# A change to a kernel

A Trainium2 kernel in raw Bass. Each change is traced through the code before it is run; then its result is given, and at the end why.

## The inputs

From the reference program:

~~~python
kernel_name = 'mk_adj_preln_d4_adj_r2_1f9b5d'
~~~

The reference program's inputs, by name, type and shape:

~~~text
x: float32 [16, 512, 256]
adj: float32 [16, 512, 512]
nodemask: bool [16, 512]
L0_gnn_W1: float32 [512, 256]
L0_gnn_b1: float32 [512]
L0_gnn_gamma: float32 [512]
L0_gnn_beta: float32 [512]
L0_gnn_W2: float32 [256, 512]
L0_gnn_b2: float32 [256]
L1_gnn_W_qkv: float32 [256, 1536]
L1_gnn_W_out: float32 [512, 256]
L1_gnn_b_out: float32 [256]
L2_gnn_w: float32 [256, 256]
L2_gnn_a: float32 [256]
L3_gnn_W: float32 [256, 512]
~~~

## The kernel

This version passes the check below. Parts that the changes do not touch are left out, as marked.

~~~python
from contextlib import ExitStack
import concourse.bass as bass
from concourse import mybir
F32 = mybir.dt.float32
F16 = mybir.dt.float16
U8 = mybir.dt.uint8
ALU = mybir.AluOpType
ACT = mybir.ActivationFunctionType
AX_X = mybir.AxisListType.X
P = 128
BATCHES = 16
NODES = 512
NT = NODES // P
D = 256
FD = D // P
DH = 512
HD = DH // P
HEADS = 8
DIM_HEAD = 64
PAIRS = HEADS // 2
EPS_LN = 1e-5
EPS_DEG = 1e-6
MIX = 0.33
TANH_RANGE = 8.0
LEAK = 0.1
MASKED = 1e30
TINY = 1.2e-38
BANKS = 3
def front_tasks():
    t4 = range(NT)
    tasks = [("load_adj",), ("mask",), ("hmat",), ("ln0",)]
    tasks += [("ht", t) for t in t4]
    tasks += [("dn",), ("h0",)]
    tasks += [("gexp", t) for t in t4]
    tasks += [("m", t) for t in t4]
    tasks += [("u", f) for f in range(FD)]
    tasks += [("w1", t) for t in t4]
    tasks += [("ln1",), ("pad",), ("ln1_apply",)]
    tasks += [("gt", h) for h in range(HD)]
    tasks += [("z", t) for t in t4]
    tasks += [("m2", t) for t in t4]
    tasks += [("x1", t) for t in t4]
    tasks += [("ln2",), ("pad",), ("h1",)]
    tasks += [("h1t", f) for f in range(FD)]
    for p in range(PAIRS):
        tasks += [("qk", p, 0), ("qk", p, 1), ("stack", p)]
    return [("F",) + t for t in tasks]
def back_tasks():
    t4 = range(NT)
    tasks = [("deg",)]
    tasks += [("at", t) for t in t4]
    tasks += [("lnb2",), ("pad",), ("h2",), ("sb",)]
    tasks += [("h2t", f) for f in range(FD)]
    tasks += [("y", t) for t in t4]
    tasks += [("pair_exp", t) for t in t4]
    tasks += [("pad",), ("pad",)]
    tasks += [("o2", t) for t in t4]
    tasks += [("lnb3",), ("pad",), ("h3",)]
    tasks += [("h3t", f) for f in range(FD)]
    tasks += [("zp", t) for t in t4]
    tasks += [("agg", t) for t in t4]
    tasks += [("store",)]
    return [("B",) + t for t in tasks]
def attention_ticks():
    tiles = HEADS * NT
    ticks = []
    for g in range(tiles + 3):
        tick = []
        if g < tiles:
            tick.append(("A", "score", g))
        if 1 <= g <= tiles:
            tick.append(("A", "norm", g - 1))
        if 2 <= g <= tiles + 1:
            tick.append(("A", "turn", g - 2))
        if g >= 3 and (g - 3) % NT == NT - 1:
            tick.append(("A", "pv", (g - 3) // NT))
        ticks.append(tick)
    return ticks
def spread(a, b):
    out, i, j = [], 0, 0
    while i < len(a) or j < len(b):
        if j >= len(b) or (i < len(a) and i * len(b) <= j * len(a)):
            out.append(a[i])
            i += 1
        else:
            out.append(b[j])
            j += 1
    return out
def body_order(with_front, with_back):
    head = [("A", "v", t) for t in range(NT)]
    if with_back:
        head += [("B", "load_adj")] + [("B", "wo", t) for t in range(NT)]
    if with_front:
        head += [("F", "load_x")]
    rest = spread(front_tasks() if with_front else [], back_tasks() if with_back else [])
    ticks = attention_ticks()
    order, done = list(head), 0
    for n, tick in enumerate(ticks):
        order += tick
        upto = len(rest) * (n + 1) // len(ticks)
        order += rest[done:upto]
        done = upto
    return order
BANK_USES = {"ht", "dn", "m", "u", "w1", "gt", "z", "m2", "x1", "h1t", "qk", "v",
             "wo", "at", "sb", "h2t", "y", "o2", "h3t", "zp", "agg"}
class Batch:
    def __init__(self, turn, offset):
        self.turn, self.offset = turn, offset
    def exists(self):
        return not isinstance(self.turn, int) or 2 * self.turn + self.offset >= 0
    def before(self, n=1):
        return Batch(self.turn, self.offset - n)
    @property
    def index(self):
        return self.turn * 2 + self.offset
    @property
    def slot(self):
        return self.offset % 2
    def nth(self, per, k):
        return self.turn * (2 * per) + (self.offset * per + k)
def parts(fori):
    yield {"F": Batch(0, 0)}, [("F", "load_x")] + front_tasks()
    yield {"F": Batch(0, 1), "A": Batch(0, 0)}, body_order(True, False)
    with fori(0, (BATCHES - 2) // 2) as turn:
        for k in (1, 2):
            yield ({"F": Batch(turn, k + 1), "A": Batch(turn, k), "B": Batch(turn, k - 1)},
                   body_order(True, True))
    yield {"A": Batch(0, BATCHES - 1), "B": Batch(0, BATCHES - 2)}, body_order(False, True)
    yield {"B": Batch(0, BATCHES - 1)}, ([("B", "load_adj")] + [("B", "wo", t) for t in range(NT)]
                                         + back_tasks())
def walk(fori, handlers, start_part=None):
    for batches, order in parts(fori):
        if start_part:
            start_part(batches, order)
        for n, (stage, name, *where) in enumerate(order):
            if name != "pad" and (stage, name) in handlers:
                handlers[stage, name](batches[stage], *where)
def gnn_kernel(nc, x, adj, nodemask, W1, b1, gamma, beta, W2, b2, Wqkv, Wout, bout, w, a, W3, out):
    with ExitStack() as ctx:
        def sb(name, shape, dt=F32):
            return ctx.enter_context(nc.sbuf_tensor(name, shape, dt))
        def sem(name):
            return ctx.enter_context(nc.semaphore(name))
        ident = sb("ident", [P, P])
        ident16 = sb("ident16", [P, P], F16)
        ones = sb("ones", [P, P])
        half_power = sb("half_power", [P, NT])
        eps_tile = sb("eps_tile", [P, NT])
        minus_one = sb("minus_one", [P, NT])
        w1t = sb("w1t", [P, FD, DH])
        w2t = sb("w2t", [P, HD, D])
        wqk = sb("wqk", [P, 2, FD, DH])
        wv = sb("wv", [P, FD, DH])
        wo = sb("wo", [P, PAIRS, D])
        wl2 = sb("wl2", [P, FD, D])
        w3t = sb("w3t", [P, FD, 2 * D])
        b1row = sb("b1row", [P, DH])
        b2row = sb("b2row", [P, D])
        boutrow = sb("boutrow", [P, D])
        warow = sb("warow", [P, D])
        gcol = sb("gcol", [P, HD])
        bcol = sb("bcol", [P, HD])
        wacol = sb("wacol", [P, FD])
        adjf = sb("adjf", [P, 2, NT, NODES])
        hmat = sb("hmat", [P, NT, NODES], F16)
        htm = sb("htm", [P, NT, NODES], F16)
        SPLIT = 2 * D + 2
        hz = sb("hz", [P, NT, SPLIT], F16)
        mm = sb("mm", [P, NT, 2, D], F16)
        colf = sb("colf", [P, FD, NODES])
        rbuf = sb("rbuf", [P, NT, DH])
        xs = sb("xs", [P, 2, NT, D])
# ... lines 173 to 183 left out
        binv = sb("binv", [P, NT])
# ... lines 185 to 213 left out
        bank = [ctx.enter_context(nc.psum_tensor(f"bank{i}", [P, 512], F32)) for i in range(BANKS)]
        psS = [ctx.enter_context(nc.psum_tensor(f"psS{i}", [P, 512], F32)) for i in range(2)]
        psT = [ctx.enter_context(nc.psum_tensor(f"psT{i}", [P, 512], F32)) for i in range(2)]
        psO = ctx.enter_context(nc.psum_tensor("psO", [P, 512], F32))
# ... lines 218 to 230 left out
        ready = {n: sem(f"{n}_ready") for n in sorted(BANK_USES | {"score", "turn", "pv"})}
        by_act = {n: sem(f"{n}_act") for n in ("ht", "m", "u", "gt", "z", "m2", "h1t", "qk", "v",
                                              "turn", "pv", "at", "sb", "h2t", "y", "h3t", "zp")}
        by_dve = {n: sem(f"{n}_dve") for n in ("dn", "m", "w1", "z", "m2", "x1", "qk", "v", "score",
                                              "turn", "pv", "wo", "o2", "agg")}
# ... lines 236 to 248 left out
        LNS = ("ln0", "ln1", "ln2", "lnb2", "lnb3")
# ... lines 250 to 275 left out
        def use_number(name, where):
            if name == "qk":
                return 2 * where[0] + where[1] + 1
            if name == "sb":
                return 4
            return (where[0] if where else 0) + 1
        sp_went = sem("sp_went")
        dve_went = sem("dve_went")
        current = {}
        def bank_uses(order):
            return [task for task in order if task[1] in BANK_USES]
        def note_part(batches, order):
            current["uses"] = bank_uses(order)
        def bank_of(b, name, *where):
            n = next(i for i, task in enumerate(current["uses"]) if task[1:] == (name,) + where)
            return bank[n % BANKS][:]
        block = ctx.enter_context(nc.Block())
        @block.sync
        def _(sp):
# ... lines 295 to 312 left out
            def load_adj(b):
# ... lines 314 to 320 left out
                elif b.before(1).exists():
# ... lines 322 to 324 left out
                    sp.sem_inc(sp_went, 1)
                sp.dma_start(adjf[:, b.slot], adj[b.index].rearrange("(t p) c -> p t c", p=P)).then_inc(adj_in, 16)
                sp.dma_start(wcol[:], adj[b.index, 0, :].rearrange("(t p) -> p t", p=P),
                             allow_slow_non_contiguous=True).then_inc(adj_in, 16)
                sp.dma_start(mcol8[:], nodemask[b.index].rearrange("(t p) -> p t", p=P),
                             allow_slow_non_contiguous=True).then_inc(mask_in, 16)
                sp.dma_start(mrow8[:], nodemask[b.index].partition_broadcast(P)).then_inc(mask_in, 16)
            def load_x(b):
                if b.before(2).exists():
                    sp.wait_ge(by_dve["wo"], b.before(2).nth(4, 4))
                    sp.sem_inc(sp_went, 1)
                sp.dma_start(xs[:, b.slot], x[b.index].rearrange("(t p) d -> p t d", p=P)).then_inc(x_in, 16)
            def stack(b, p):
                sp.wait_ge(by_act["qk"], b.nth(8, 2 * p + 2))
                sp.sem_inc(sp_went, 1)
                sp.wait_ge(by_dve["qk"], b.nth(8, 2 * p + 2))
                sp.sem_inc(sp_went, 1)
                if b.before().exists():
                    sp.wait_ge(ready["score"], b.before().nth(32, 8 * p + 8))
                    sp.sem_inc(sp_went, 1)
                for e in range(2):
# ... lines 346 to 351 left out
            def load_adjb(b):
                if b.before().exists():
                    sp.wait_ge(ready["agg"], b.before().nth(4, 4))
                    sp.sem_inc(sp_went, 1)
                sp.dma_start(adjb[:], adj[b.index].rearrange("(t p) c -> p t c", p=P)).then_inc(adjb_in, 16)
            def store(b):
                sp.wait_ge(by_dve["agg"], b.nth(4, 4))
                sp.sem_inc(sp_went, 1)
                sp.wait_ge(sum_done, b.nth(4, 4))
                sp.sem_inc(sp_went, 1)
                sp.dma_start(out[b.index].rearrange("(t p) d -> p t d", p=P), hb[:]).then_inc(out_stored, 16)
# ... lines 363 to 366 left out
        def _(pool):
# ... lines 368 to 378 left out
            def ln_scales(name, chain):
                def scales(b):
# ... lines 381 to 387 left out
                    pool.tensor_tensor(vpe[:, chain], moments[:, chain, :, 0], rstd[:, chain],
                                       ALU.mult).then_inc(ln_scale[name], 1)
                    pool.wait_ge(ln_scale[name], b.nth(4, 3))
                    pool.tensor_tensor(nmr[:, chain], vpe[:, chain], minus_one[:],
                                       ALU.mult).then_inc(ln_scale[name], 1)
                return scales
            def h0(b):
                pool.wait_ge(h0_done, b.nth(4, 4))
                pool.tensor_tensor(xs[:, b.slot], xs[:, b.slot], hrow[:], ALU.add).then_inc(xh_done, 1)
                pool.wait_ge(h0_high, b.nth(1, 1))
                pool.tensor_tensor(hz[:, :, D + 2:], hrow[:], hz[:, :, 0:D], ALU.subtract).then_inc(h0_low, 1)
                pool.wait_ge(xh_done, b.nth(2, 1))
                pool.tensor_tensor(xs[:, b.slot], xs[:, b.slot],
                                   b2row[:].unsqueeze(1).to_broadcast([P, NT, D]), ALU.add).then_inc(xh_done, 1)
            def gexp(b, t):
                tile = adjf[:, b.slot, t, :]
                pool.wait_ge(gexp_done, b.nth(4, t + 1))
                pool.wait_ge(hmat_done, b.nth(1, 1))
                pool.tensor_tensor(tile, tile, colf[:, t % 2, :], ALU.add).then_inc(gadd_done, 1)
                pool.wait_ge(gadd_done, b.nth(8, 2 * t + 1))
                pool.wait_ge(mask_done, b.nth(4, 4))
                pool.tensor_tensor(tile, tile, mrow[:], ALU.mult).then_inc(gadd_done, 1)
                pool.wait_ge(gadd_done, b.nth(8, 2 * t + 2))
                pool.tensor_tensor(tile, tile, mcol[:, t:t + 1].to_broadcast([P, NODES]),
                                   ALU.mult).then_inc(shared_done, 1)
            def h1(b):
                pool.wait_ge(h1_done, b.nth(4, 4))
                pool.tensor_tensor(xs[:, b.slot], xs[:, b.slot],
                                   boutrow[:].unsqueeze(1).to_broadcast([P, NT, D]), ALU.add).then_inc(xbias_done, 1)
            def pair_exp(b, t):
                pool.wait_ge(pexp_done, b.nth(4, t + 1))
                pool.wait_ge(by_act["at"], b.nth(4, t + 1))
                pool.tensor_tensor(th[:, t, :], th[:, t, :], adjb[:, t, :], ALU.mult).then_inc(pair_done, 1)
            walk(pool.Fori, {("F", "ln0"): ln_scales("ln0", 0), ("F", "h0"): h0, ("F", "gexp"): gexp,
                             ("F", "ln1"): ln_scales("ln1", 0), ("F", "ln2"): ln_scales("ln2", 0),
# ... lines 423 to 425 left out
        def _(act):
# ... lines 427 to 433 left out
            def ht(b, t):
                act.wait_ge(ready["ht"], b.nth(4, t + 1))
                act.activation(htm[:, t, :], bank_of(b, "ht", t).bitcast(F16)[:, 0:NODES], ACT.Copy)\
                    .then_inc(by_act["ht"], 1)
            def h0(b):
                act.wait_ge(ln_scale["ln0"], b.nth(4, 4))
                act.wait_ge(x_in, b.nth(16, 16))
                for t in range(NT):
                    act.activation(hrow[:, t, :], xs[:, b.slot, t, :], ACT.Relu, bias=nmr[:, 0, t:t + 1],
                                   scale=rstd[:, 0, t:t + 1]).then_inc(h0_done, 1)
            def gexp(b, t):
                act.wait_ge(adj_in, b.nth(32, 32))
                if t == 0 and b.before().exists():
                    act.wait_ge(ready["v"], b.before().nth(4, 4))
                if t >= 2:
                    act.wait_ge(gadd_done, b.nth(8, 2 * (t - 2) + 1))
                act.activation(colf[:, t % 2, :], adjf[:, b.slot, t, :], ACT.Exp, scale=-1.0).then_inc(gexp_done, 1)
            def m(b, t):
                act.wait_ge(binv_done, b.nth(8, 2 * t + 2))
                act.activation(mm[:, t, 0, :], bank_of(b, "m", t)[:, 0:D], ACT.Copy,
                               scale=binv[:, t:t + 1]).then_inc(by_act["m"], 1)
            def u(b, f):
                act.wait_ge(ready["u"], b.nth(2, f + 1))
                act.wait_ge(gadd_done, b.nth(8, 7))
                act.activation(colf[:, f, :], bank_of(b, "u", f), ACT.Copy).then_inc(by_act["u"], 1)
            def w1(b, t):
                act.wait_ge(by_dve["w1"], b.nth(4, t + 1))
                act.activation(rbuf[:, t, :], rbuf[:, t, :], ACT.Relu).then_inc(relu_done, 1)
            def ln1_apply(b):
                act.wait_ge(ln_scale["ln1"], b.nth(4, 4))
                for t in range(NT):
                    act.activation(rbuf[:, t, :], rbuf[:, t, :], ACT.Identity, bias=nmr[:, 0, t:t + 1],
                                   scale=rstd[:, 0, t:t + 1]).then_inc(g1_done, 1)
            def gt(b, h):
                act.wait_ge(ready["gt"], b.nth(4, h + 1))
                act.activation(rbuf[:, :, h * P:(h + 1) * P],
                               bank_of(b, "gt", h).rearrange("p (t n) -> p t n", t=NT), ACT.Identity,
                               bias=bcol[:, h:h + 1], scale=gcol[:, h:h + 1]).then_inc(by_act["gt"], 1)
            def z(b, t):
                act.wait_ge(ready["z"], b.nth(4, t + 1))
                act.activation(hz[:, t, 0:D], bank_of(b, "z", t)[:, 0:D], ACT.Copy).then_inc(by_act["z"], 1)
            def m2(b, t):
                act.wait_ge(ready["m2"], b.nth(4, t + 1))
                act.activation(mm[:, t, 0, :], bank_of(b, "m2", t)[:, 0:D], ACT.Copy,
                               scale=binv[:, t:t + 1]).then_inc(by_act["m2"], 1)
            def h1(b):
                act.wait_ge(ln_scale["ln2"], b.nth(4, 4))
                for t in range(NT):
                    act.activation(hrow[:, t, :], xs[:, b.slot, t, :], ACT.Relu, bias=nmr[:, 0, t:t + 1],
                                   scale=rstd[:, 0, t:t + 1]).then_inc(h1_done, 1)
            def h1t(b, f):
                act.wait_ge(ready["h1t"], b.nth(2, f + 1))
                act.activation(colf[:, f, :], bank_of(b, "h1t", f), ACT.Copy).then_inc(by_act["h1t"], 1)
            def qk(b, p, c):
                act.wait_ge(ready["qk"], b.nth(8, 2 * p + c + 1))
                if p >= 2:
                    act.wait_ge(stack_in[p - 2], b.nth(128, 128))
                elif b.before().exists():
                    act.wait_ge(stack_in[p + 2], b.before().nth(128, 128))
                act.activation(nat[:, p % 2, 2 * c, :], bank_of(b, "qk", p, c), ACT.Copy).then_inc(by_act["qk"], 1)
            def v(b, t):
                act.wait_ge(ready["v"], b.nth(4, t + 1))
                act.activation(vs[:, t, :, 0, :], bank_of(b, "v", t).rearrange("p (h d) -> p h d", h=HEADS),
                               ACT.Copy).then_inc(by_act["v"], 1)
            def score(b, g):
                act.wait_ge(nbias_done, b.nth(32, g + 1))
                if g >= NT:
                    act.wait_ge(attn_done, b.nth(32, g - NT + 1))
                elif b.before().exists():
                    act.wait_ge(attn_done, b.before().nth(32, 32 - NT + g + 1))
                act.activation(sm[:, g % NT, :], sm[:, g % NT, :], ACT.Exp, bias=nbias[:, g % NT:g % NT + 1],
                               scale=escale[:, b.slot, g % NT:g % NT + 1],
                               accum_out=esum[:, g % NT:g % NT + 1]).then_inc(exp_done, 1)
            def turn(b, g):
                act.wait_ge(ready["turn"], b.nth(32, g + 1))
                h, t = g // NT, g % NT
                if h >= 2:
                    act.wait_ge(ready["pv"], b.nth(8, h - 1))
                act.activation(pt[:, h % 2, 0, :, t * P:(t + 1) * P],
                               psT[g % 2][:].rearrange("p (j n) -> p j n", j=NT), ACT.Copy).then_inc(by_act["turn"], 1)
            def pv(b, h):
                act.wait_ge(ready["pv"], b.nth(8, h + 1))
                if h >= 1:
                    act.wait_ge(by_dve["pv"], b.nth(8, h))
                elif b.before().exists():
                    act.wait_ge(by_dve["pv"], b.before().nth(8, 8))
                act.activation(otmp[:], psO[DIM_HEAD:P, :], ACT.Copy).then_inc(by_act["pv"], 1)
            def at(b, t):
                act.wait_ge(ready["at"], b.nth(4, t + 1))
                act.wait_ge(deg_step, b.nth(3, 1))
                act.activation(adjb[:, t, :], bank_of(b, "at", t), ACT.Copy).then_inc(by_act["at"], 1)
            def h2(b):
                act.wait_ge(ln_scale["lnb2"], b.nth(4, 4))
                if b.before().exists():
                    act.wait_ge(out_stored, b.before().nth(16, 16))
                for t in range(NT):
                    act.activation(hb[:, t, :], xb[:, t, :], ACT.Relu, bias=nmr[:, 1, t:t + 1],
                                   scale=rstd[:, 1, t:t + 1]).then_inc(h2_done, 1)
            def sb_(b):
                act.wait_ge(ready["sb"], b.nth(1, 1))
                for j in range(NT):
                    act.activation(th[:, :, j * P:(j + 1) * P],
                                   bank_of(b, "sb").rearrange("p (t n) -> p t n", t=NT), ACT.Tanh,
                                   bias=sj8[:, j:j + 1], scale=1.0 / TANH_RANGE).then_inc(by_act["sb"], 1)
            def h2t(b, f):
                act.wait_ge(ready["h2t"], b.nth(2, f + 1))
                act.activation(hbt[:, f, :], bank_of(b, "h2t", f), ACT.Copy).then_inc(by_act["h2t"], 1)
            def y(b, t):
                act.wait_ge(ready["y"], b.nth(4, t + 1))
                if b.before().exists():
                    act.wait_ge(by_dve["agg"], b.before().nth(4, 4))
                act.activation(yz[:, t, 0:D], bank_of(b, "y", t)[:, 0:D], ACT.Copy).then_inc(by_act["y"], 1)
            def pair_exp(b, t):
                act.wait_ge(leaky_done, b.nth(4, t + 1))
                act.activation(th[:, t, :], th[:, t, :], ACT.Exp, scale=TANH_RANGE).then_inc(pexp_done, 1)
            def h3(b):
                act.wait_ge(ln_scale["lnb3"], b.nth(4, 4))
                act.wait_ge(sj_done, b.nth(5, 4))
                for t in range(NT):
                    act.activation(hb[:, t, :], xb[:, t, :], ACT.Relu, bias=nmr[:, 1, t:t + 1],
                                   scale=rstd[:, 1, t:t + 1]).then_inc(h3_done, 1)
            def h3t(b, f):
                act.wait_ge(ready["h3t"], b.nth(2, f + 1))
                act.activation(hbt[:, f, :], bank_of(b, "h3t", f), ACT.Copy).then_inc(by_act["h3t"], 1)
            def zp(b, t):
                act.wait_ge(ready["zp"], b.nth(4, t + 1))
                act.activation(yz[:, t, 0:D], bank_of(b, "zp", t)[:, 0:D], ACT.Copy).then_inc(by_act["zp"], 1)
                act.activation(hb[:, t, :], bank_of(b, "zp", t)[:, D:], ACT.Copy).then_inc(by_act["zp"], 1)
            walk(act.Fori, {
                ("F", "ht"): ht, ("F", "h0"): h0, ("F", "gexp"): gexp, ("F", "m"): m, ("F", "u"): u,
# ... lines 564 to 569 left out
        def _(dve):
# ... lines 571 to 576 left out
            for f in range(FD):
                dve.tensor_scalar(hb[:, f, 0:P], ident[:], wacol[:, f:f + 1], None, ALU.mult).then_inc(s_wa, 1)
            dve.wait_ge(s_wturn, FD + HD + 2 * FD + 1)
            dve.tensor_copy(warow[:], bank[2][:, 0:D]).then_inc(s_wready, 1)
            def mask(b):
                dve.wait_ge(mask_in, b.nth(32, 32))
                if b.before(2).exists():
                    dve.wait_ge(exp_done, b.before(2).nth(32, 32))
                dve.tensor_copy(mrow[:], mrow8[:]).then_inc(mask_done, 1)
                dve.tensor_copy(mcol[:], mcol8[:]).then_inc(mask_done, 1)
                dve.wait_ge(mask_done, b.nth(4, 2))
                dve.tensor_scalar(mbias[:, b.slot], mrow[:], 1.0, MASKED, ALU.subtract, ALU.mult).then_inc(mask_done, 1)
                dve.tensor_scalar(escale[:, b.slot], mcol[:], DIM_HEAD ** -0.5, None, ALU.mult).then_inc(mask_done, 1)
            def hmat_(b):
                dve.wait_ge(adj_in, b.nth(32, 32))
                dve.tensor_scalar(hmat[:], adjf[:, b.slot], 0.0, None, ALU.not_equal).then_inc(hmat_done, 1)
                dve.tensor_copy(wcol2[:, :, 0], wcol[:]).then_inc(wcol_done, 1)
                dve.wait_ge(wcol_done, b.nth(2, 1))
                dve.tensor_tensor(wcol2[:, :, 1], wcol[:], wcol2[:, :, 0], ALU.subtract).then_inc(wcol_done, 1)
            def norm(name, chain, source, arrived):
                def moments_of(b):
                    arrived(b)
                    for t in range(NT):
                        dve.bn_stats(stats[:, chain, t, :], source(b)[:, t, :]).then_inc(ln_stats[name], 1)
                    for t in range(NT):
                        dve.wait_ge(ln_stats[name], b.nth(4, t + 1))
                        dve.sem_inc(dve_went, 1)
                        dve.bn_aggr(moments[:, chain, t, :], stats[:, chain, t, :]).then_inc(ln_moments[name], 1)
                return moments_of
            def dn(b):
                dve.wait_ge(ready["dn"], b.nth(1, 1))
                dve.reduce_sum(dsum[:], bank_of(b, "dn")[:, 0:2 * NT].rearrange("p (t c) -> p t c", c=2), AX_X)\
                    .then_inc(by_dve["dn"], 1)
                dve.wait_ge(by_dve["dn"], b.nth(1, 1))
                dve.tensor_scalar(dpos[:], dsum[:], 0.0, None, ALU.is_gt).then_inc(dn_step, 1)
                dve.tensor_scalar(dinv[:], dsum[:], TINY, None, ALU.max).then_inc(dn_step, 1)
                dve.wait_ge(dn_step, b.nth(4, 2))
                dve.reciprocal(dinv[:], dinv[:]).then_inc(dn_step, 1)
                dve.wait_ge(dn_step, b.nth(4, 3))
                dve.tensor_tensor(dinv[:], dinv[:], dpos[:], ALU.mult).then_inc(dn_step, 1)
            def h0(b):
                dve.wait_ge(h0_done, b.nth(4, 4))
                dve.tensor_copy(hz[:, :, 0:D], hrow[:]).then_inc(h0_high, 1)
            def m(b, t):
                dve.wait_ge(ready["m"], b.nth(4, t + 1))
                dve.tensor_scalar(binv[:, t:t + 1], bank_of(b, "m", t)[:, D:D + 1], 1.0, None, ALU.max)\
                    .then_inc(binv_done, 1)
                dve.wait_ge(binv_done, b.nth(8, 2 * t + 1))
                dve.reciprocal(binv[:, t:t + 1], binv[:, t:t + 1]).then_inc(binv_done, 1)
                dve.wait_ge(by_act["m"], b.nth(4, t + 1))
                dve.scalar_tensor_tensor(mm[:, t, 1, :], bank_of(b, "m", t)[:, 0:D], binv[:, t:t + 1],
                                         mm[:, t, 0, :], ALU.mult, ALU.subtract).then_inc(by_dve["m"], 1)
            def w1(b, t):
                dve.wait_ge(ready["w1"], b.nth(4, t + 1))
                dve.wait_ge(dn_step, b.nth(4, 4))
                dve.scalar_tensor_tensor(rbuf[:, t, :], bank_of(b, "w1", t), dinv[:, t:t + 1], b1row[:],
                                         ALU.mult, ALU.add).then_inc(by_dve["w1"], 1)
            def z(b, t):
                dve.wait_ge(by_act["z"], b.nth(4, t + 1))
                dve.tensor_tensor(hz[:, t, D + 2:], bank_of(b, "z", t)[:, 0:D], hz[:, t, 0:D], ALU.subtract)\
                    .then_inc(by_dve["z"], 1)
            def m2(b, t):
                dve.wait_ge(by_act["m2"], b.nth(4, t + 1))
                dve.scalar_tensor_tensor(mm[:, t, 1, :], bank_of(b, "m2", t)[:, 0:D], binv[:, t:t + 1],
                                         mm[:, t, 0, :], ALU.mult, ALU.subtract).then_inc(by_dve["m2"], 1)
            def x1(b, t):
                dve.wait_ge(ready["x1"], b.nth(4, t + 1))
                dve.wait_ge(xh_done, b.nth(2, 2))
                dve.scalar_tensor_tensor(xs[:, b.slot, t, :], bank_of(b, "x1", t)[:, 0:D], dinv[:, t:t + 1],
                                         xs[:, b.slot, t, :], ALU.mult, ALU.add).then_inc(by_dve["x1"], 1)
            def qk(b, p, c):
                dve.wait_ge(by_act["qk"], b.nth(8, 2 * p + c + 1))
                dve.tensor_tensor(nat[:, p % 2, 2 * c + 1, :], bank_of(b, "qk", p, c), nat[:, p % 2, 2 * c, :],
                                  ALU.subtract).then_inc(by_dve["qk"], 1)
            def v(b, t):
                dve.wait_ge(by_act["v"], b.nth(4, t + 1))
                dve.tensor_tensor(vs[:, t, :, 1, :], bank_of(b, "v", t).rearrange("p (h d) -> p h d", h=HEADS),
                                  vs[:, t, :, 0, :], ALU.subtract).then_inc(by_dve["v"], 1)
            def score(b, g):
                s = slice(g % NT, g % NT + 1)
                dve.wait_ge(ready["score"], b.nth(32, g + 1))
                if g >= NT:
                    dve.wait_ge(ready["turn"], b.nth(32, g - NT + 1))
                elif b.before().exists():
                    dve.wait_ge(ready["turn"], b.before().nth(32, 32 - NT + g + 1))
                dve.sem_inc(dve_went, 1)
                dve.tensor_tensor_reduce(sm[:, g % NT, :], psS[g % 2][:], mbias[:, b.slot], 1.0, -3.4e38,
                                         ALU.add, ALU.max, smax[:, s]).then_inc(by_dve["score"], 1)
                dve.wait_ge(by_dve["score"], b.nth(32, g + 1))
                dve.scalar_tensor_tensor(nbias[:, s], smax[:, s], -1.0, escale[:, b.slot, s], ALU.mult,
                                         ALU.mult).then_inc(nbias_done, 1)
            def norm_(b, g):
                s = slice(g % NT, g % NT + 1)
                dve.wait_ge(exp_done, b.nth(32, g + 1))
                dve.reciprocal(einv[:, s], esum[:, s]).then_inc(einv_done, 1)
                dve.wait_ge(einv_done, b.nth(32, g + 1))
                if g < NT:
                    dve.wait_ge(shared_done, b.nth(4, g + 1))
                dve.scalar_tensor_tensor(sm[:, g % NT, :], sm[:, g % NT, :], einv[:, s],
                                         adjf[:, b.slot, g % NT, :], ALU.mult, ALU.add).then_inc(attn_done, 1)
            def turn(b, g):
                h, t = g // NT, g % NT
                dve.wait_ge(by_act["turn"], b.nth(32, g + 1))
                cols = slice(t * P, (t + 1) * P)
                dve.tensor_tensor(pt[:, h % 2, 1, :, cols], psT[g % 2][:].rearrange("p (j n) -> p j n", j=NT),
                                  pt[:, h % 2, 0, :, cols], ALU.subtract).then_inc(by_dve["turn"], 1)
            def pv(b, h):
                dve.wait_ge(by_act["pv"], b.nth(8, h + 1))
                if h == 0 and b.before().exists():
                    dve.wait_ge(ready["wo"], b.before().nth(4, 4))
                rows = slice((h % 2) * DIM_HEAD, (h % 2 + 1) * DIM_HEAD)
                dve.tensor_tensor(ot[rows, h // 2, :], psO[0:DIM_HEAD, :], otmp[:], ALU.add).then_inc(by_dve["pv"], 1)
            def wo_(b, t):
                dve.wait_ge(ready["wo"], b.nth(4, t + 1))
                dve.wait_ge(xbias_done, b.nth(1, 1))
                dve.scalar_tensor_tensor(xb[:, t, :], bank_of(b, "wo", t)[:, 0:D], MIX, xs[:, b.slot, t, :],
                                         ALU.mult, ALU.add).then_inc(by_dve["wo"], 1)
            def deg_(b):
                dve.wait_ge(adjb_in, b.nth(16, 16))
                dve.reduce_sum(deg[:], adjb[:], AX_X).then_inc(deg_step, 1)
                dve.wait_ge(deg_step, b.nth(3, 1))
                dve.tensor_scalar(rdeg[:], deg[:], EPS_DEG, None, ALU.max).then_inc(deg_step, 1)
                dve.wait_ge(deg_step, b.nth(3, 2))
                dve.reciprocal(rdeg[:], rdeg[:]).then_inc(deg_step, 1)
            def h2(b):
                for t in range(NT):
                    dve.wait_ge(h2_done, b.nth(4, t + 1))
                    if t == 0 and b.before().exists():
                        dve.wait_ge(ready["o2"], b.before().nth(4, 4))
                    dve.tensor_tensor_reduce(th[:, 1 + t // 2, t % 2 * D:(t % 2 + 1) * D], hb[:, t, :], warow[:], 1.0, 0.0, ALU.mult, ALU.add,
                                             sj[:, t:t + 1]).then_inc(sj_done, 1)
                dve.wait_ge(sj_done, b.nth(5, 4))
                dve.tensor_scalar(sj8[:], sj[:], 1.0 / TANH_RANGE, None, ALU.mult).then_inc(sj_done, 1)
                for t in range(NT):
                    dve.tensor_scalar(th[:, 0, t * P:(t + 1) * P], ident[:], sj[:, t:t + 1], None, ALU.mult)\
                        .then_inc(diag_done, 1)
            def pair_exp(b, t):
                dve.wait_ge(by_act["sb"], b.nth(4, 4))
                dve.scalar_tensor_tensor(th[:, t, :], th[:, t, :], LEAK, th[:, t, :], ALU.mult, ALU.max)\
                    .then_inc(leaky_done, 1)
            def o2(b, t):
                s = slice(t, t + 1)
                dve.wait_ge(ready["o2"], b.nth(4, t + 1))
                dve.reciprocal(rden[:, s], bank_of(b, "o2", t)[:, D:D + 1]).then_inc(rden_done, 1)
                dve.wait_ge(rden_done, b.nth(8, 2 * t + 1))
                dve.tensor_tensor(rden[:, s], rden[:, s], deg[:, s], ALU.mult).then_inc(rden_done, 1)
                dve.wait_ge(rden_done, b.nth(8, 2 * t + 2))
                dve.scalar_tensor_tensor(xb[:, t, :], bank_of(b, "o2", t)[:, 0:D], rden[:, s], xb[:, t, :],
                                         ALU.mult, ALU.add).then_inc(by_dve["o2"], 1)
            def agg(b, t):
                dve.wait_ge(ready["agg"], b.nth(4, t + 1))
                dve.scalar_tensor_tensor(hb[:, t, :], bank_of(b, "agg", t)[:, 0:D], rdeg[:, t:t + 1],
                                         hb[:, t, :], ALU.mult, ALU.add).then_inc(by_dve["agg"], 1)
                dve.wait_ge(by_dve["agg"], b.nth(4, t + 1))
                dve.scalar_tensor_tensor(hb[:, t, :], hb[:, t, :], 0.0, xb[:, t, :], ALU.max, ALU.add)\
                    .then_inc(sum_done, 1)
            def x_here(b):
                dve.wait_ge(x_in, b.nth(16, 16))
            def relu_here(b):
                dve.wait_ge(relu_done, b.nth(4, 4))
            def x1_here(b):
                dve.wait_ge(by_dve["x1"], b.nth(4, 4))
            def x2_here(b):
                dve.wait_ge(by_dve["wo"], b.nth(4, 4))
            def x3_here(b):
                dve.wait_ge(by_dve["o2"], b.nth(4, 4))
            walk(dve.Fori, {
                ("F", "mask"): mask, ("F", "hmat"): hmat_, ("F", "dn"): dn, ("F", "h0"): h0, ("F", "m"): m,
                ("F", "ln0"): norm("ln0", 0, lambda b: xs[:, b.slot], x_here),
                ("F", "ln1"): norm("ln1", 0, lambda b: rbuf[:], relu_here),
                ("F", "ln2"): norm("ln2", 0, lambda b: xs[:, b.slot], x1_here),
                ("F", "w1"): w1, ("F", "z"): z, ("F", "m2"): m2, ("F", "x1"): x1, ("F", "qk"): qk,
                ("A", "v"): v, ("A", "score"): score, ("A", "norm"): norm_, ("A", "turn"): turn, ("A", "pv"): pv,
                ("B", "wo"): wo_, ("B", "deg"): deg_, ("B", "h2"): h2, ("B", "pair_exp"): pair_exp,
                ("B", "lnb2"): norm("lnb2", 1, lambda b: xb[:], x2_here),
                ("B", "lnb3"): norm("lnb3", 1, lambda b: xb[:], x3_here),
                ("B", "o2"): o2, ("B", "agg"): agg}, note_part)
        @block.tensor
        def _(pe):
            pe.wait_ge(s_wload, 16 * 17)
            pe.wait_ge(s_const, 7)
            sources = ([[rbuf[:, h, f * P:(f + 1) * P] for h in range(HD)] for f in range(FD)]
                       + [[th[:, o, h * P:(h + 1) * P] for o in range(FD)] for h in range(HD)]
                       + [[th[:, FD + o, (1 - half) * D + f * P:(1 - half) * D + (f + 1) * P] for o in range(FD)]
                          for f in range(FD) for half in range(2)])
            for n, blocks in enumerate(sources):
                if n >= 2:
                    pe.wait_ge(s_wcopy, n - 1)
                for i, src in enumerate(blocks):
                    last = pe.transpose(bank[n % 2][:, i * P:(i + 1) * P], src, ident[:])
                last.then_inc(s_wturn, 1)
            pe.wait_ge(s_wa, 2 * FD)
            for f in range(FD):
                last = pe.matmul(bank[2][:, f * P:(f + 1) * P], ones[:], hb[:, f, 0:P], start=True, stop=True)
            last.then_inc(s_wturn, 1)
            pe.wait_ge(s_wready, 1)
            pe.wait_ge(s_wcopy, len(sources))
            state = {}
            def start_part(batches, order):
                note_part(batches, order)
                state["batches"], state["uses"] = batches, bank_uses(order)
                if "A" in batches:
                    pe.wait_ge(by_dve["qk"], batches["A"].nth(8, 8))
                if "B" in batches and batches["B"].before().exists():
                    pe.wait_ge(by_dve["agg"], batches["B"].before().nth(4, 4))
                if "B" in batches and "A" not in batches:
                    pe.wait_ge(by_dve["v"], batches["B"].nth(4, 4))
            def claim(b, stage, name, *where):
                n = state["uses"].index((stage, name) + where)
                if n >= BANKS:
                    s, before, *at_ = state["uses"][n - BANKS]
                    sems, per = freed[before]
                    if before == "zp":
                        per, k = 8, 2 * at_[0] + 2
                    else:
                        k = use_number(before, at_)
                    pe.wait_ge(sems[before], state["batches"][s].nth(per, k))
                return bank[n % BANKS][:]
            def ht(b, t):
                pe.wait_ge(hmat_done, b.nth(1, 1))
                out_ = claim(b, "F", "ht", t).bitcast(F16)
                for i in range(NT):
                    last = pe.transpose(out_[:, i * P:(i + 1) * P], hmat[:, i, t * P:(t + 1) * P], ident16[:])
                last.then_inc(ready["ht"], 1)
            def dn(b):
                pe.wait_ge(by_act["ht"], b.nth(4, 4))
                pe.wait_ge(wcol_done, b.nth(2, 2))
                out_ = claim(b, "F", "dn")
                for i in range(NT):
                    for e in range(NT):
                        last = pe.matmul(out_[:, 2 * i:2 * i + 2], htm[:, e, i * P:(i + 1) * P], wcol2[:, e, :],
                                         start=(e == 0), stop=(e == NT - 1))
                last.then_inc(ready["dn"], 1)
            def m(b, t):
                pe.wait_ge(h0_low, b.nth(1, 1))
                out_ = claim(b, "F", "m", t)
                for i in range(NT):
                    lhs = hmat[:, i, t * P:(t + 1) * P]
                    pe.matmul(out_[:, 0:D + 2], lhs, hz[:, i, 0:D + 2], start=(i == 0), stop=False)
                    last = pe.matmul(out_[:, 0:D], lhs, hz[:, i, D + 2:], start=False, stop=(i == NT - 1))
                last.then_inc(ready["m"], 1)
            def u(b, f):
                pe.wait_ge(by_dve["m"], b.nth(4, 4))
                out_ = claim(b, "F", "u", f)
                for e in range(NT):
                    for part in range(2):
                        last = pe.matmul(out_, mm[:, e, part, f * P:(f + 1) * P], htm[:, e, :],
                                         start=(e == 0 and part == 0), stop=(e == NT - 1 and part == 1))
                last.then_inc(ready["u"], 1)
            def w1(b, t):
                pe.wait_ge(by_act["u"], b.nth(2, 2))
                out_ = claim(b, "F", "w1", t)
                for f in range(FD):
                    last = pe.matmul(out_, colf[:, f, t * P:(t + 1) * P], w1t[:, f, :],
                                     start=(f == 0), stop=(f == FD - 1))
                last.then_inc(ready["w1"], 1)
            def gt(b, h):
                pe.wait_ge(g1_done, b.nth(4, 4))
                out_ = claim(b, "F", "gt", h)
                for t in range(NT):
                    last = pe.transpose(out_[:, t * P:(t + 1) * P], rbuf[:, t, h * P:(h + 1) * P], ident[:])
                last.then_inc(ready["gt"], 1)
            def z(b, t):
                pe.wait_ge(by_act["gt"], b.nth(4, 4))
                out_ = claim(b, "F", "z", t)
                for h in range(HD):
                    last = pe.matmul(out_[:, 0:D], rbuf[:, t, h * P:(h + 1) * P], w2t[:, h, :],
                                     start=(h == 0), stop=(h == HD - 1))
                last.then_inc(ready["z"], 1)
            def m2(b, t):
                pe.wait_ge(by_dve["z"], b.nth(4, 4))
                out_ = claim(b, "F", "m2", t)
                for i in range(NT):
                    lhs = hmat[:, i, t * P:(t + 1) * P]
                    pe.matmul(out_[:, 0:D], lhs, hz[:, i, 0:D], start=(i == 0), stop=False)
                    last = pe.matmul(out_[:, 0:D], lhs, hz[:, i, D + 2:], start=False, stop=(i == NT - 1))
                last.then_inc(ready["m2"], 1)
            def x1(b, t):
                pe.wait_ge(by_dve["m2"], b.nth(4, 4))
                out_ = claim(b, "F", "x1", t)
                for e in range(NT):
                    for part in range(2):
                        last = pe.matmul(out_[:, 0:D], htm[:, e, t * P:(t + 1) * P], mm[:, e, part, :],
                                         start=(e == 0 and part == 0), stop=(e == NT - 1 and part == 1))
                last.then_inc(ready["x1"], 1)
            def turned_rows(name, stage, done, source):
                def rows(b, f):
                    pe.wait_ge(done, b.nth(4, 4))
                    out_ = claim(b, stage, name, f)
                    for t in range(NT):
                        last = pe.transpose(out_[:, t * P:(t + 1) * P], source[:, t, f * P:(f + 1) * P], ident[:])
                    last.then_inc(ready[name], 1)
                return rows
            def qk(b, p, c):
                pe.wait_ge(by_act["h1t"], b.nth(2, 2))
                out_ = claim(b, "F", "qk", p, c)
                for f in range(FD):
                    last = pe.matmul(out_, wqk[:, c, f, p * P:(p + 1) * P], colf[:, f, :],
                                     start=(f == 0), stop=(f == FD - 1))
                last.then_inc(ready["qk"], 1)
            def v(b, t):
                pe.wait_ge(by_act["h1t"], b.nth(2, 2))
                out_ = claim(b, "A", "v", t)
                for f in range(FD):
                    last = pe.matmul(out_, colf[:, f, t * P:(t + 1) * P], wv[:, f, :],
                                     start=(f == 0), stop=(f == FD - 1))
                last.then_inc(ready["v"], 1)
            def score(b, g):
                h, t = g // NT, g % NT
                pe.wait_ge(stack_in[h // 2], b.nth(128, 128))
                if g >= 2:
                    pe.wait_ge(by_dve["score"], b.nth(32, g - 1))
                elif b.before().exists():
                    pe.wait_ge(by_dve["score"], b.before().nth(32, 31 + g))
                for part in range(2):
                    last = pe.matmul(psS[g % 2][:], qs[:, h, t * P:(t + 1) * P], ks[:, h, part, :],
                                     start=(part == 0), stop=(part == 1))
                last.then_inc(ready["score"], 1)
            def turn(b, g):
                pe.wait_ge(attn_done, b.nth(32, g + 1))
                if g >= 2:
                    pe.wait_ge(by_dve["turn"], b.nth(32, g - 1))
                elif b.before().exists():
                    pe.wait_ge(by_dve["turn"], b.before().nth(32, 31 + g))
                for j in range(NT):
                    last = pe.transpose(psT[g % 2][:, j * P:(j + 1) * P], sm[:, g % NT, j * P:(j + 1) * P], ident[:])
                last.then_inc(ready["turn"], 1)
            def pv(b, h):
                pe.wait_ge(by_dve["turn"], b.nth(32, NT * (h + 1)))
                if h == 0:
                    pe.wait_ge(by_dve["v"], b.nth(4, 4))
                if h >= 1:
                    pe.wait_ge(by_dve["pv"], b.nth(8, h))
                elif b.before().exists():
                    pe.wait_ge(by_dve["pv"], b.before().nth(8, 8))
                for j in range(NT):
                    for part in range(2):
                        last = pe.matmul(psO[:], vs[:, j, h].rearrange("p c d -> p (c d)"), pt[:, h % 2, part, j, :],
                                         start=(j == 0 and part == 0), stop=(j == NT - 1 and part == 1))
                last.then_inc(ready["pv"], 1)
            def wo_(b, t):
                pe.wait_ge(by_dve["pv"], b.nth(8, 8))
                out_ = claim(b, "B", "wo", t)
                for p in range(PAIRS):
                    last = pe.matmul(out_[:, 0:D], ot[:, p, t * P:(t + 1) * P], wo[:, p, :],
                                     start=(p == 0), stop=(p == PAIRS - 1))
                last.then_inc(ready["wo"], 1)
            def at(b, t):
                pe.wait_ge(adjb_in, b.nth(16, 16))
                out_ = claim(b, "B", "at", t)
                for j in range(NT):
                    last = pe.transpose(out_[:, j * P:(j + 1) * P], adjb[:, t, j * P:(j + 1) * P], ident[:])
                last.then_inc(ready["at"], 1)
            def sb_(b):
                pe.wait_ge(diag_done, b.nth(4, 4))
                out_ = claim(b, "B", "sb")
                pe.matmul(out_, ones[:], th[:, 0, :], start=True, stop=True).then_inc(ready["sb"], 1)
            def y(b, t):
                pe.wait_ge(by_act["h2t"], b.nth(2, 2))
                out_ = claim(b, "B", "y", t)
                for f in range(FD):
                    last = pe.matmul(out_[:, 0:D], hbt[:, f, t * P:(t + 1) * P], wl2[:, f, :],
                                     start=(f == 0), stop=(f == FD - 1))
                last.then_inc(ready["y"], 1)
            def o2(b, t):
                pe.wait_ge(pair_done, b.nth(4, t + 1))
                pe.wait_ge(by_act["y"], b.nth(4, 4))
                out_ = claim(b, "B", "o2", t)
                for j in range(NT):
                    last = pe.matmul(out_[:, 0:D + 1], th[:, t, j * P:(j + 1) * P], yz[:, j, 0:D + 1],
                                     start=(j == 0), stop=(j == NT - 1))
                last.then_inc(ready["o2"], 1)
            def zp(b, t):
                pe.wait_ge(by_act["h3t"], b.nth(2, 2))
                out_ = claim(b, "B", "zp", t)
                for f in range(FD):
                    last = pe.matmul(out_, hbt[:, f, t * P:(t + 1) * P], w3t[:, f, :],
                                     start=(f == 0), stop=(f == FD - 1))
                last.then_inc(ready["zp"], 1)
            def agg(b, t):
                pe.wait_ge(by_act["zp"], b.nth(8, 8))
                out_ = claim(b, "B", "agg", t)
                for j in range(NT):
                    last = pe.matmul(out_[:, 0:D], adjb[:, t, j * P:(j + 1) * P], yz[:, j, 0:D],
                                     start=(j == 0), stop=(j == NT - 1))
                last.then_inc(ready["agg"], 1)
# ... lines 963 to 969 left out
_INS = ["x", "adj", "nodemask", "L0_gnn_W1", "L0_gnn_b1", "L0_gnn_gamma", "L0_gnn_beta", "L0_gnn_W2",
        "L0_gnn_b2", "L1_gnn_W_qkv", "L1_gnn_W_out", "L1_gnn_b_out", "L2_gnn_w", "L2_gnn_a", "L3_gnn_W"]
_OUTS = [((BATCHES, NODES, D), "float32")]
def kernel(**inputs):
# ... lines 974 to 979 left out
    for name in _INS:
# ... lines 981 to 984 left out
        args.append(nc.dram_tensor(f"in_{name}_dram", a.shape, _mybir.dt.from_np(a.dtype), kind="ExternalInput").ap())
    for i, (shape, dtype) in enumerate(_OUTS):
        dt = _mybir.dt.from_np(_np.dtype(dtype))
        args.append(nc.dram_tensor(f"out_{i}_dram", shape, dt, kind="ExternalOutput").ap())
# ... lines 989 to 993 left out
~~~

## The check

Each version is built for the chip and then run in the instruction-level simulator with its race detector on. The run must end, and the outputs must be finite and agree with the reference within bounds. A version can fail by a data race, a semaphore race, a deadlock, NaN or inf, wrong values, a read of memory that it has not written, or a refusal by the build. The simulator fills memory that was never written with NaN and refuses most reads of bytes that still belong to an earlier tile.

## Change 1, to the kernel above

~~~diff
--- before.py
+++ after.py
@@ -26,6 +26,18 @@
 MASKED = 1e30
 TINY = 1.2e-38
 BANKS = 3
+def with_lows(order):
+    out, waiting = [], []
+    for task in order:
+        out.append(task)
+        if task[1] in BANK_USES:
+            out += waiting
+            waiting = []
+            if task[1] in SPLIT_PRODUCTS:
+                waiting = [(task[0], task[1] + "_low") + task[2:]]
+                if task[1] == "qk" and task[3] == 1:
+                    waiting.append(("F", "stack", task[2]))
+    return out + waiting
 def front_tasks():
     t4 = range(NT)
     tasks = [("load_adj",), ("mask",), ("hmat",), ("ln0",)]
@@ -42,8 +54,7 @@
     tasks += [("x1", t) for t in t4]
     tasks += [("ln2",), ("pad",), ("h1",)]
     tasks += [("h1t", f) for f in range(FD)]
-    for p in range(PAIRS):
-        tasks += [("qk", p, 0), ("qk", p, 1), ("stack", p)]
+    tasks += [("qk", p, c) for p in range(PAIRS) for c in range(2)]
     return [("F",) + t for t in tasks]
 def back_tasks():
     t4 = range(NT)
@@ -70,10 +81,15 @@
             tick.append(("A", "score", g))
         if 1 <= g <= tiles:
             tick.append(("A", "norm", g - 1))
+        tick.append(None)
         if 2 <= g <= tiles + 1:
             tick.append(("A", "turn", g - 2))
+        tick.append(None)
+        if 2 <= g <= tiles + 1:
+            tick.append(("A", "turn_low", g - 2))
         if g >= 3 and (g - 3) % NT == NT - 1:
             tick.append(("A", "pv", (g - 3) // NT))
+        tick.append(None)
         ticks.append(tick)
     return ticks
 def spread(a, b):
@@ -94,15 +110,21 @@
         head += [("F", "load_x")]
     rest = spread(front_tasks() if with_front else [], back_tasks() if with_back else [])
     ticks = attention_ticks()
-    order, done = list(head), 0
-    for n, tick in enumerate(ticks):
-        order += tick
-        upto = len(rest) * (n + 1) // len(ticks)
-        order += rest[done:upto]
-        done = upto
-    return order
+    order, done, seen = list(head), 0, 0
+    places = sum(task is None for tick in ticks for task in tick)
+    for tick in ticks:
+        for task in tick:
+            if task:
+                order.append(task)
+                continue
+            seen += 1
+            upto = len(rest) * seen // places
+            order += rest[done:upto]
+            done = upto
+    return with_lows(order)
 BANK_USES = {"ht", "dn", "m", "u", "w1", "gt", "z", "m2", "x1", "h1t", "qk", "v",
              "wo", "at", "sb", "h2t", "y", "o2", "h3t", "zp", "agg"}
+SPLIT_PRODUCTS = {"m", "z", "m2", "qk", "v"}
 class Batch:
     def __init__(self, turn, offset):
         self.turn, self.offset = turn, offset
@@ -119,7 +141,7 @@
     def nth(self, per, k):
         return self.turn * (2 * per) + (self.offset * per + k)
 def parts(fori):
-    yield {"F": Batch(0, 0)}, [("F", "load_x")] + front_tasks()
+    yield {"F": Batch(0, 0)}, with_lows([("F", "load_x")] + front_tasks())
     yield {"F": Batch(0, 1), "A": Batch(0, 0)}, body_order(True, False)
     with fori(0, (BATCHES - 2) // 2) as turn:
         for k in (1, 2):
@@ -617,15 +639,16 @@
             def h0(b):
                 dve.wait_ge(h0_done, b.nth(4, 4))
                 dve.tensor_copy(hz[:, :, 0:D], hrow[:]).then_inc(h0_high, 1)
+            def m_low(b, t):
+                dve.wait_ge(by_act["m"], b.nth(4, t + 1))
+                dve.scalar_tensor_tensor(mm[:, t, 1, :], bank_of(b, "m", t)[:, 0:D], binv[:, t:t + 1],
+                                         mm[:, t, 0, :], ALU.mult, ALU.subtract).then_inc(by_dve["m"], 1)
             def m(b, t):
                 dve.wait_ge(ready["m"], b.nth(4, t + 1))
                 dve.tensor_scalar(binv[:, t:t + 1], bank_of(b, "m", t)[:, D:D + 1], 1.0, None, ALU.max)\
                     .then_inc(binv_done, 1)
                 dve.wait_ge(binv_done, b.nth(8, 2 * t + 1))
                 dve.reciprocal(binv[:, t:t + 1], binv[:, t:t + 1]).then_inc(binv_done, 1)
-                dve.wait_ge(by_act["m"], b.nth(4, t + 1))
-                dve.scalar_tensor_tensor(mm[:, t, 1, :], bank_of(b, "m", t)[:, 0:D], binv[:, t:t + 1],
-                                         mm[:, t, 0, :], ALU.mult, ALU.subtract).then_inc(by_dve["m"], 1)
             def w1(b, t):
                 dve.wait_ge(ready["w1"], b.nth(4, t + 1))
                 dve.wait_ge(dn_step, b.nth(4, 4))
@@ -742,11 +765,11 @@
                 dve.wait_ge(by_dve["o2"], b.nth(4, 4))
             walk(dve.Fori, {
                 ("F", "mask"): mask, ("F", "hmat"): hmat_, ("F", "dn"): dn, ("F", "h0"): h0, ("F", "m"): m,
-                ("F", "ln0"): norm("ln0", 0, lambda b: xs[:, b.slot], x_here),
+                ("F", "m_low"): m_low, ("F", "ln0"): norm("ln0", 0, lambda b: xs[:, b.slot], x_here),
                 ("F", "ln1"): norm("ln1", 0, lambda b: rbuf[:], relu_here),
                 ("F", "ln2"): norm("ln2", 0, lambda b: xs[:, b.slot], x1_here),
-                ("F", "w1"): w1, ("F", "z"): z, ("F", "m2"): m2, ("F", "x1"): x1, ("F", "qk"): qk,
-                ("A", "v"): v, ("A", "score"): score, ("A", "norm"): norm_, ("A", "turn"): turn, ("A", "pv"): pv,
+                ("F", "w1"): w1, ("F", "z_low"): z, ("F", "m2_low"): m2, ("F", "x1"): x1, ("F", "qk_low"): qk,
+                ("A", "v_low"): v, ("A", "score"): score, ("A", "norm"): norm_, ("A", "turn_low"): turn, ("A", "pv"): pv,
                 ("B", "wo"): wo_, ("B", "deg"): deg_, ("B", "h2"): h2, ("B", "pair_exp"): pair_exp,
                 ("B", "lnb2"): norm("lnb2", 1, lambda b: xb[:], x2_here),
                 ("B", "lnb3"): norm("lnb3", 1, lambda b: xb[:], x3_here),
~~~

### Trace

**Step 1. The diff, hunk by hunk.**
- `with_lows` is new. It walks a task list, and after each task named in `BANK_USES` it emits the `_low` tasks queued by the previous bank use. It touches the order that every engine walks.
- `front_tasks` drops the explicit `("stack", p)` entries; `with_lows` now queues `("F", "stack", p)` after `qk_low` of `c == 1`.
- `attention_ticks` adds `None` places and a `turn_low` entry.
- `body_order` inserts front and back tasks at those places and returns `with_lows(order)`.
- `SPLIT_PRODUCTS` names m, z, m2, qk, v.
- `parts` wraps the first part in `with_lows`.
- The VectorE `m` is split: `m` keeps the `binv` work, and `m_low` takes the subtraction that writes `mm[:, t, 1, :]` and increments `by_dve["m"]`.
- The VectorE table moves z, m2, qk, v, turn to their `_low` keys; x1, w1, wo, o2, agg and dn keep their plain keys.

**Step 2. What `with_lows` does to a run of tasks.** The body is `out.append(task)`, then for a bank use `out += waiting`, then a fresh `waiting`. So the low of bank use n stands immediately after bank use n+1, not before it. For the first part (`F` alone, batch 0) the middle of the list becomes:
m0, m1, m_low0, m2nd tile, m_low1, m3, m_low2, u0, m_low3, u1, w1_0, and so on.
Is the bank lookup still sound? `bank_uses` filters on `task[1] in BANK_USES`, and `"m_low"` is not a member, so numbering follows the plain tasks. `bank_of(b, "m", t)` inside `m_low` still matches `("m", t)`. The lookup holds.

**Step 3. Bank release with the delayed low.** Could TensorE need a bank whose low comes too late? `claim` for use n waits on use n-3. For m3, the earlier use is m0, whose low follows m1 on VectorE. VectorE reaches m_low0 after `ready["m"]` is 2, and TensorE's first two m products depend on `h0_low` and on older banks. m_low0 then needs `by_act["m"]` 1, and ScalarE's m0 needs `binv_done` 2, which VectorE's m0 gives. That chain moves. With `BANKS = 3`, one use of delay fits.

The contents of `freed` are left out; the claim depends on it, but the steps below do not need it.

**Step 4. `binv` and the split `m`.** Does m_low0 read `binv[:, 0:1]` settled? It waits for `by_act["m"]` at t + 1, and ScalarE's m waits for `binv_done` at 2t + 2, the reciprocal's increment. m1 writes column 1 only. The removed block carried one wait, `by_act["m"]`, and it travels with `m_low`. Closed by the `binv_done` wait.

**Step 5. Boundary m to u.** u0 on TensorE runs `pe.wait_ge(by_dve["m"], b.nth(4, 4))`, so 4 for batch 0. The fourth increment comes from m_low3, which stands after u0 in the list. VectorE has no `("F", "u")` handler, so its own stream goes m3, m_low2, m_low3 with nothing of u between. ScalarE has m3 before u0. The fourth increment arrives and u0 starts.

**Step 6. Boundary z to m2.** The list is z3, z_low2, m2_0, z_low3, m2_1, m2_low0. TensorE's m2_0 waits for `by_dve["z"]` at 4, given by z_low3. On VectorE the key `("F", "m2")` is gone, replaced by `("F", "m2_low")`, so VectorE skips m2_0 and goes straight from z_low2 to z_low3. ScalarE's z3 precedes its m2_0. This boundary passes too.

**Step 7. Boundary m2 to x1.** In `front_tasks` the lines `tasks += [("m2", t) for t in t4]` and `tasks += [("x1", t) for t in t4]` are adjacent. In the first part nothing else is merged in. The list is therefore:
m2_2, m2_low1, m2_3, m2_low2, x1_0, m2_low3, x1_1, x1_2, x1_3.

Unlike u and m2, x1 does have a plain VectorE key: `("F", "x1"): x1`. Does that handler wait before m2_low3 is reached? VectorE's stream is m2_low2, then x1_0, then m2_low3. x1_0 begins with `dve.wait_ge(ready["x1"], b.nth(4, t + 1))`, which is 1 for batch 0, t = 0.

Who increments `ready["x1"]`? Only TensorE's x1, at its end. Its first line is `pe.wait_ge(by_dve["m2"], b.nth(4, 4))`, which is 4.

Who increments `by_dve["m2"]`? Only the VectorE handler now keyed `m2_low`, once per tile. Before x1_0 it has run for tiles 0, 1 and 2, so the value is 3. The fourth run sits behind x1_0 in the same stream.

TensorE waits for 4 with the semaphore at 3; VectorE waits for `ready["x1"]` at 1 with it at 0. The Trainium skill's overview says each engine has its own instruction stream and that engines synchronise only through semaphores; its PSUM page calls the VectorE queue strict FIFO. Nothing lets VectorE pass the earlier wait to reach m2_low3.

**Step 8. Could some other increment break the circle?** The `by_dve` entry for "m2" has no other printed increment, and batch 0 is the first use, so no surplus count exists. In `body_order` parts an A or B bank use might fall between m2_3 and x1_0 and release m2_low3 earlier, but those parts come after the stuck one on both engines.

**Step 9. The remaining places.** v_low, qk_low and `turn_low`: pv waits for `by_dve["turn"]`, and `turn_low` precedes pv in the tick. `start_part` waits for `by_dve["qk"]` at 8, and the last qk_low comes from `return out + waiting`. The `stack` entry follows its qk_low; its DMAs stand in unprinted lines. None of these is reached by the first part before x1_0 except as later work.

Is an earlier fault possible before the stop? Steps 3 to 6 order each bank read by `by_act` or `ready`, and the skill's bank-collision rule is met since ScalarE's increment precedes VectorE's read of the same bank. No earlier race appears in the printed lines.

**Step 10. Weighing.** The circle of step 7 lies in the first batch's front part, holds on every schedule, and needs no timing chance. The forecast is a stop: TensorE held at `by_dve["m2"]` of 4, VectorE held at `ready["x1"]` of 1, with ScalarE, GpSimd and the DMA queue soon held behind them.

Verdict before the run: it deadlocks (chance of passing: 2 in 100).

### Result

The version deadlocked.

~~~text
DeadlockException: Deadlock detected!
simulate(): machine quiescent with 27 timeline(s) still parked — deadlock:
  core 0 I-1026: parked on SemWait { wait: SyncWait { sync_type: semaphore, id: 196, ant_name: Some("ln2_scale"), wait_mode: sem_ge_imm, wait_value: Some(4), wait_reg: None }, receive_overhead_ns: 8 }
  core 0 I-2919: parked on SemWait { wait: SyncWait { sync_type: semaphore, id: 136, ant_name: Some("x1_ready"), wait_mode: sem_ge_imm, wait_value: Some(1), wait_reg: None }, receive_overhead_ns: 11 }
  core 0 I-528: parked on SemWait { wait: SyncWait { sync_type: semaphore, id: 191, ant_name: Some("ln2_moments"), wait_mode: sem_ge_imm, wait_value: Some(4), wait_reg: None }, receive_overhead_ns: 35 }
[cut]
~~~

## Trying a fix

Step 7 of the trace found this fault: I-2919, parked on `x1_ready` at 1, is VectorE's x1_0, ahead of m2_low3 in its stream. The lines on `ln2_moments` and `ln2_scale`, both at 4, belong to later work. m2_low3 must precede x1_0, so `with_lows` has to flush there.

~~~diff
--- before.py
+++ after.py
@@ -30,4 +30,7 @@
     out, waiting = [], []
     for task in order:
+        if task[1] == "x1":
+            out += waiting
+            waiting = []
         out.append(task)
         if task[1] in BANK_USES:
~~~

m2_low3 now precedes x1_0 on VectorE, so `by_dve["m2"]` reaches 4 before the wait for `ready["x1"]`. The u and m2 boundaries have no plain VectorE handler, and wo0 does not need v_low3. An earlier low only frees its bank sooner, and no count changes. The risk left is in the loop parts, which the stop hid: front and back tasks now stand at places inside a tick, and the left-out SP waits cannot be checked. A pass is likely. Chance of passing: 87 in 100.

The patched version passed the check.

The pass confirms the flush before x1_0 and shows that the stop hid no fault that the check finds; it was not run on a chip. The patch cures the fault and gives up only the delay of m2_low3 past x1_0. "has to flush there" is too strong: plain keys for both z and m2 would also put that subtraction first, at the price of part of the change. The plain key `("F", "m2"): m2` alone would not do: VectorE's m2_0 would then stand before z_low3, and TensorE's m2_0 waits for z_low3's increment of `by_dve["z"]`. No other printed place needs mending.

## Why change 1 failed

The rule is that a task on an in-order queue must not wait for something that needs a later task of the same queue. It comes from the code's waits and the skill's PSUM page, which calls VectorE's queue strict FIFO. Before the change, VectorE's `m2` handler did the subtraction in its own task, so all four increments came ahead of x1. A chip would hang as well, because the skill's hang page names unsatisfiable semaphore waits as a cause; not run.

The trace in hindsight. The forecast of a deadlock was right, and step 7, which decided it, holds.

Step 9's reason is too broad for `m`: VectorE's `m` reads column D of the bank before ScalarE's `m` reads it, and `binv_done` orders those two reads. Step 8 is wrong that an A or B bank use might fall between m2_3 and x1_0: the only A bank use is v, which stands in `head`, and the only back task that `spread` puts between them is h3, which is not a bank use.

The result settles step 10's VectorE half. It agrees that ScalarE is held too, since `ln2_scale` at 4 is the wait in ScalarE's `h1`. TensorE's park and the DMA queue's are not among the lines shown.

Step 3 mentioned the left-out contents of `freed`, and step 9 leaned on partly unprinted lines of `stack`; neither carries the verdict. The patched version's pass agrees with both.

To carry over. When a change delays part of a task behind the next task on an in-order engine queue, check for every task that now stands before the delayed part whether its handler on the same engine waits, directly or through another engine, for something that needs the delayed part's increment.
